# A change to a kernel

A Trainium2 kernel in Tile for eight cores. Each change is traced through the code before it is run; then its result is given, and at the end why.

## The inputs

From the reference program:

~~~python
kernel_name = 'mk_seq_postln_d2_jaxref_r8_9afc93'
~~~

The reference program's inputs, by name, type and shape, before any split over the cores:

~~~text
L0_attn_hidden_states: bfloat16 [4, 512, 256]
L0_attn_w_qkv: bfloat16 [256, 768]
L0_attn_b_qkv: bfloat16 [768]
L0_attn_w_out: bfloat16 [256, 256]
L0_attn_b_out: bfloat16 [256]
L0_ffn_amp_w: bfloat16 [256, 256]
L0_ffn_amp_b: bfloat16 [256]
L0_ffn_ph_w: bfloat16 [256, 256]
L0_ffn_ph_b: bfloat16 [256]
L0_ffn_ent_w: bfloat16 [2, 256, 1024]
L0_ffn_ent_b: bfloat16 [2, 1024]
L0_ffn_ent_pw: bfloat16 [2, 1024, 256]
L0_ffn_ent_pb: bfloat16 [2, 256]
L0_ffn_path_w: bfloat16 [2, 2, 256, 256]
L0_ffn_path_b: bfloat16 [2, 2, 256]
L0_ffn_phase: bfloat16 [2, 2, 256]
L0_ffn_ln3_g: bfloat16 [2, 256]
L0_ffn_ln3_b: bfloat16 [2, 256]
L0_ffn_ln4_g: bfloat16 [2, 256]
L0_ffn_ln4_b: bfloat16 [2, 256]
L1_attn_cos: bfloat16 [512, 16]
L1_attn_sin: bfloat16 [512, 16]
L1_attn_Wq: bfloat16 [256, 256]
L1_attn_Wk: bfloat16 [256, 256]
L1_attn_Wv: bfloat16 [256, 256]
L1_attn_Wo: bfloat16 [256, 256]
L1_ffn_W1: bfloat16 [6, 1024, 256]
L1_ffn_B1: bfloat16 [6, 1024]
L1_ffn_W2: bfloat16 [6, 256, 1024]
L1_ffn_B2: bfloat16 [6, 256]
L1_ffn_LN_G: bfloat16 [5, 256]
L1_ffn_LN_B: bfloat16 [5, 256]
~~~

## The kernel

This version passes the check below. Parts that the changes do not touch are left out, as marked.

~~~python
import math
import numpy as np
import ml_dtypes
import concourse.tile as tile
import concourse.bass as bass
from concourse import mybir
AF = mybir.ActivationFunctionType
OP = mybir.AluOpType
BF = mybir.dt.bfloat16
F32 = mybir.dt.float32
I32 = mybir.dt.int32
AX = mybir.AxisListType
def input_shard_spec():
    return {"L0_attn_hidden_states": (("core_a", "core_b"), None, None)}
def _tables():
# ... lines 16 to 24 left out
        for half in range(2):
# ... lines 26 to 47 left out
    ident = np.eye(128)
# ... lines 49 to 51 left out
    hsel = np.zeros((128, 8))
    for h in range(8):
        hsel[16 * h:16 * h + 16, h] = 1.0
    e0 = np.zeros((128, 256))
    e0[0] = 1.0
    cst = np.concatenate([ident, bd, hsel, e0], axis=1)
# ... lines 58 to 61 left out
def kernel(tc, ins, outs):
    nc = tc.nc
    T = _tables()
    tbl = {k: nc.inline_tensor(v, name="tbl_" + k) for k, v in T.items()}
    out = outs[0]
    I = {k: v for k, v in ins.items()}
    from contextlib import ExitStack
    with ExitStack() as es:
# ... lines 70 to 72 left out
        def C(shape, name, dt=BF):
            return cpool.tile(shape, dt, name=name)
        def W(shape, tag, dt=BF, bufs=2):
            return wpool.tile(shape, dt, name=tag, tag=tag, bufs=bufs)
        def PA(name, shape=(128, 512), dt=F32):
            return psum.tile(list(shape), dt, name=name, tag="A", bufs=4)
        def PB(name, shape=(128, 512), dt=F32):
            return psum.tile(list(shape), dt, name=name, tag="B", bufs=2)
        alt = [0]
        def PD(name, shape=(128, 512), dt=F32):
            return psum.tile(list(shape), dt, name=name, tag="D", bufs=1)
        def PX(name, shape=(128, 512), dt=F32):
            return psum.tile(list(shape), dt, name=name, tag="C", bufs=1)
        def PC(name, shape=(128, 512), dt=F32):
            alt[0] += 1
            return PD(name, shape, dt) if alt[0] % 2 else PX(name, shape, dt)
        pid_sp = nc.sync.partition_id()
        hb_sp = pid_sp % 2
        pid_v = nc.vector.partition_id()
        hb_v = pid_v % 2
        x = I["L0_attn_hidden_states"]
        xT = C([128, 2, 512], "xT")
# ... lines 95 to 104 stand in the diff
        e0 = cst[:, 264:520]
        tk = C([128, 512], "tk")
        nc.sync.dma_start(out=tk[:], in_=tbl["tk"][:, :])
        tq = C([128, 256], "tq")
        nc.sync.dma_start(out=tq[:], in_=tbl["tq"][bass.ds(hb_sp * 128, 128), :])
        msk = C([128, 2, 64], "msk")
        nc.sync.dma_start(out=msk[:], in_=tbl["mask"][bass.ds(hb_sp * 128, 128), :].rearrange("p (a b) -> p a b", b=64))
        warm = C([128, 272], "warm")
        nc.vector.memset(warm[:], 0.0)
        wact = C([128, 2], "wact", F32)
        nc.vector.memset(wact[:], 0.0)
        wqa = C([128, 2, 16, 32], "wqa")
        wka = C([128, 2, 16, 32], "wka")
# ... lines 118 to 121 left out
        va = C([128, 4, 16, 17], "va")
        nc.gpsimd.memset(va[:, :, :, 16:17], 1.0)
        nc.gpsimd.memset(wb[0:1, 0, :, 28:29], 1.0)
        def augment(eng, dk, dq, src):
            n = dk.shape[1]
            rep = lambda d, lo, w: src[:, :, lo:lo + w].unsqueeze(2).to_broadcast([d.shape[0], n, 2, w])
            swp = dk[:, :, 20:28].rearrange("p n (r c) -> p n r c", r=2)
            eng.tensor_copy(out=dk[:, :, 0:12], in_=src[:, :, 20:32])
            eng.tensor_copy(out=dk[:, :, 12:20].rearrange("p n (r c) -> p n r c", r=2), in_=rep(dk, 16, 4))
            eng.tensor_copy(out=swp[:, :, :, 0:2], in_=rep(dk, 18, 2))
            eng.tensor_copy(out=swp[:, :, :, 2:4], in_=rep(dk, 16, 2))
            eng.tensor_copy(out=dq[:, :, 0:12], in_=src[:, :, 4:16])
# ... lines 134 to 142 stand in the diff
            nonlocal r0
            nc.gpsimd.dma_start(out=rows[r0:r0 + n, :], in_=ap)
            R[key] = r0
            r0 += n
        bvap = I["L0_attn_b_qkv"].rearrange("(a h c) -> a h c", a=2, h=8)[:, :, 32:48]
# ... lines 148 to 154 stand in the diff
        addrows("amp_b", I["L0_ffn_amp_b"].rearrange("(a p) -> a p", p=128), 2)
        addrows("ph_b", I["L0_ffn_ph_b"].rearrange("(a p) -> a p", p=128), 2)
        for nm in ("ln3_g", "ln3_b", "ln4_g", "ln4_b"):
            addrows(nm, I["L0_ffn_" + nm].rearrange("l (a p) -> (l a) p", p=128), 4)
        rws = C([128, 5, 256], "rws")
        nc.gpsimd.memset(rws[:], 0.0)
        entpb = C([1, 2, 256], "entpb")
        nc.gpsimd.dma_start(out=entpb[:], in_=I["L0_ffn_ent_pb"][None, :, :])
        addrows("LN_G", I["L1_ffn_LN_G"].rearrange("l (a p) -> (l a) p", p=128), 10)
        addrows("LN_B", I["L1_ffn_LN_B"].rearrange("l (a p) -> (l a) p", p=128), 10)
        addrows("B1", I["L1_ffn_B1"].rearrange("i (t p) -> (i t) p", p=128), 48)
        addrows("B2", I["L1_ffn_B2"].rearrange("i (t p) -> (i t) p", p=128), 12)
        def load_w(key, kt, n, eng=nc.sync, ap=None):
            t = C([128, kt, n], "w_" + key)
            a = I[key] if ap is None else ap
            eng.dma_start(out=t[:], in_=a.rearrange("(k p) f -> p k f", p=128))
# ... lines 171 to 175 left out
        wout = load_w("L0_attn_w_out", 2, 256)
        ampw = load_w("L0_ffn_amp_w", 2, 256)
        phw = load_w("L0_ffn_ph_w", 2, 256)
        entT, entp = [], []
        pathT = [[None, None], [None, None]]
        for l in range(2):
# ... lines 182 to 184 left out
            entp.append(t)
            for p in range(2):
                pathT[l][p] = load_wT(f"path{l}{p}", I["L0_ffn_path_w"][l, p], 2, 256)
        wq1 = load_wT("q1", I["L1_attn_Wq"], 2, 256)
        wk1 = load_wT("k1", I["L1_attn_Wk"], 2, 256)
        wv1 = load_wT("v1", I["L1_attn_Wv"], 2, 256)
        wo1 = load_wT("o1", I["L1_attn_Wo"], 2, 256)
        w1T, w2T = [], []
        for i in range(6):
            w1T.append(load_wT(f"f1_{i}", I["L1_ffn_W1"][i], 2, 1024))
            w2T.append(load_wT(f"f2_{i}", I["L1_ffn_W2"][i], 8, 256))
        mhalf = C([128, 1], "mhalf", F32)
        nc.vector.memset(mhalf[:], -0.5)
        negone = C([128, 1], "negone", F32)
        nc.vector.memset(negone[:], -1.0)
        stats = []
        for i in range(4):
            st = C([128, 9], f"stat{i}", F32)
# ... lines 203 to 218 stand in the diff
            for k in range(2):
                nc.tensor.matmul(pv[:], xT[:, k, 128 * kb:128 * kb + 128], wqkv[:, k, :].rearrange("p (h c) -> p h c", c=48)[:, :, 32:48], start=(k == 0), stop=(k == 1))
            nc.scalar.copy(out=va[:, kb, :, 0:16], in_=pv[:].rearrange("p (h c) -> p h c", c=16))
        kT = C([128, 4, 512], "kT")
        qT = C([128, 4, 256], "qT")
        bcol = C([128, 8], "bcol", F32)
        def qk(t):
            pk = PX("pk")
            if t == 0:
                pbias = PA("pbias", (128, 8))
                for u in range(8):
                    nc.tensor.matmul(pbias[:, u:u + 1], wb[:, u // 4, 4 * (u % 4):4 * (u % 4) + 4, :].rearrange("p h c -> p (h c)"), e0[:, 0:1], start=True, stop=True)
                nc.vector.tensor_copy(out=bcol[:], in_=pbias[:])
            for k in range(2):
                nc.tensor.matmul(pk[:], wka[:, k, 4 * t:4 * t + 4, :].rearrange("p h c -> p (h c)"), xT[:, k, :], start=(k == 0), stop=(k == 1))
            pq = PD("pq", (128, 256))
            for k in range(2):
                nc.tensor.matmul(pq[:], wqa[:, k, 4 * t:4 * t + 4, :].rearrange("p h c -> p (h c)"), xqT[:, k, :], start=(k == 0), stop=(k == 1))
            nc.vector.scalar_tensor_tensor(out=kT[:, t, :], in0=pk[:], scalar=bcol[:, t:t + 1], in1=tk[:], op0=OP.add, op1=OP.mult)
            nc.vector.scalar_tensor_tensor(out=qT[:, t, :], in0=pq[:], scalar=bcol[:, 4 + t:5 + t], in1=tq[:], op0=OP.add, op1=OP.mult)
        def attention(po, fill):
            groups = [("A", 0, 0), ("A", 0, 1), ("A", 1, 0), ("A", 1, 1), ("A", 2, 0), ("A", 2, 1), ("A", 3, 0), ("B", 0), ("A", 3, 1), ("B", 1)]
            ps, pt = {}, {}
            def mm(o, j, t, kb):
                return lambda: nc.tensor.matmul(o, kT[32 * j:32 * j + 32, t, 128 * kb:128 * kb + 128], qT[32 * j:32 * j + 32, t, 0:256 - 64 * kb], start=True, stop=True, tile_position=(32 * j, 0))
            def scores(g):
# ... lines 245 to 247 left out
                for u in range(2):
                    if g[0] == "A":
                        j = 2 * g[2] + u
                        for kb, lo, n in ((0, 0, 256), (1, 256, 192), (3, 448, 64)):
                            todo[u].append(mm(tiles[u][:, lo:lo + n], j, g[1], kb))
                    else:
                        j = 2 * g[1] + u
                        for t in range(4):
                            todo[u].append(mm(tiles[u][:, 128 * t:128 * t + 128], j, t, 2))
                for a, b in zip(*todo):
                    a()
                    b()
            def exps(g):
                p = W([128, 2, 512], "p" + g[0], bufs=4 if g[0] == "A" else 2)
                pt[g] = p
                for u in range(2):
# ... lines 264 to 286 stand in the diff
            def edge(tt, first):
                nc.tensor.matmul(po[tt][:], warm[:, 0:128], warm[:].rearrange("p (h c) -> p h c", c=17), start=first, stop=not first)
            edge(0, True)
            edge(1, True)
            scores(groups[0])
            fill(-1)
            for i, g in enumerate(groups):
                exps(g)
                if i + 1 < len(groups):
                    scores(groups[i + 1])
                if i:
                    pv(groups[i - 1])
                fill(i)
# ... lines 300 to 336 stand in the diff
                nc.tensor.matmul(pc0[:], colb[:, R["bv"] + k:R["bv"] + k + 1], wout[:, k, :], start=(k == 0), stop=False)
            for k in range(2):
# ... lines 339 to 362 stand in the diff
                    nc.tensor.matmul(pw[:, 128 * ft:128 * ft + 128], pbm[:, i:i + 1], ident, start=(p == 0), stop=(p == 1))
            nc.vector.tensor_copy(out=rws[0:1, 3 + l, :], in_=pw[:])
        po = [PB("po0", (128, 16, 17)), PB("po1", (128, 16, 17))]
        qk(0)
        def fill(i):
            if i == -1:
# ... lines 369 to 385 stand in the diff
        def resid(py, zT, tt, stop=False):
            for k in range(2):
                nc.tensor.matmul(py[:, 128 * k:128 * k + 128], zT[:, k, 128 * tt:128 * tt + 128], ident, start=False, stop=stop and k == 1)
        def lin(py, zT, w, tt, start=False, stop=True):
            for k in range(2):
                nc.tensor.matmul(py[:, 0:256], zT[:, k, 128 * tt:128 * tt + 128], w[:, k, :], start=start and k == 0, stop=stop and k == 1)
        lnc = [0]
        def ln_stats(py):
            st = stats[lnc[0] % 4]
            lnc[0] += 1
            nc.vector.bn_stats(st[:, 0:6], py[:, 0:256])
            mv = W([128, 2], "mv", F32, 4)
            nc.vector.bn_aggr(mv[:], st[:])
            rs = W([128, 1], "rs", F32, 4)
            nc.gpsimd.tensor_tensor(rs[:], mv[:, 1:2], mhalf[:], OP.pow)
            return mv, rs
        def ln_final(py, dst):
            mv, rs = ln_stats(py)
            nc.vector.tensor_scalar(dst, py[:, 0:256], mv[:, 0:1], rs[:], OP.subtract, OP.mult)
        def ln_T(py, dstT, g=None, b=None, both_v=False):
            mv, rs = ln_stats(py)
            yc = W([128, 256], "yc", bufs=3)
            nc.vector.tensor_scalar(yc[:], py[:, 0:256], mv[:, 0:1], None, OP.subtract)
            dg = W([128, 128], "dg", bufs=3)
            nc.vector.tensor_scalar(dg[:], ident, rs[:], None, OP.mult)
            pt = PC("pt", (128, 2, 128))
            for k in range(2):
                nc.tensor.matmul(pt[:, k, :], yc[:, 128 * k:128 * k + 128], dg[:], start=True, stop=True)
            if g is None:
                nc.scalar.copy(out=dstT, in_=pt[:])
            else:
                for k in range(2):
                    if k == 0 and not both_v:
                        nc.scalar.activation(dstT[:, k, :], pt[:, k, :], AF.Identity, bias=b[k], scale=g[k])
                    else:
                        nc.vector.tensor_scalar(dstT[:, k, :], pt[:, k, :], g[k], b[k], OP.mult, OP.add)
        def transp(xn, dstT):
            pt = PC("ptb", (128, 2, 128), BF)
# ... lines 424 to 593 stand in the diff
~~~

## The check

Each version is built for the chip and then run in the instruction-level simulator with its race detector on. The run must end, and the outputs must be finite and agree with the reference within bounds. A version can fail by a data race, a semaphore race, a deadlock, NaN or inf, wrong values, a read of memory that it has not written, or a refusal by the build. The simulator fills memory that was never written with NaN and refuses most reads of bytes that still belong to an earlier tile. Tile gives a tile its slot at its first write; tiles of one tag take their slots in the order in which the code first writes them, while other ready work may be reordered; a deadlock over slots is found when the kernel is built.

## Change 1, to the kernel above

~~~diff
--- before.py
+++ after.py
@@ -95,10 +95,13 @@
         nc.sync.dma_start(out=xT[:], in_=x[0, :, :], transpose=True)
         wqkv = C([128, 2, 768], "wqkv")
         nc.scalar.dma_start(out=wqkv[:], in_=I["L0_attn_w_qkv"].rearrange("(k p) f -> p k f", p=128))
+        rows3 = C([32, 128], "rows3")
+        nc.vector.memset(rows3[:], 0.0)
+        nc.gpsimd.dma_start(out=rows3[0:8, :], in_=I["L0_ffn_phase"].rearrange("l p (a f) -> (l p a) f", f=128))
         bq = C([1, 768], "bq")
         nc.gpsimd.dma_start(out=bq[:], in_=I["L0_attn_b_qkv"][None, :])
         cst = C([128, 520], "cst")
-        nc.scalar.dma_start(out=cst[:], in_=tbl["cst"][:, :])
+        nc.sync.dma_start(out=cst[:], in_=tbl["cst"][:, :])
         ident = cst[:, 0:128]
         bdm = cst[:, 128:256]
         hsel = cst[:, 256:264]
@@ -134,9 +137,7 @@
             eng.tensor_copy(out=dq[:, :, 12:28].rearrange("p n (r c) -> p n r c", r=4), in_=src[:, :, 0:4].unsqueeze(2).to_broadcast([dq.shape[0], n, 4, 4]))
         augment(nc.gpsimd, wb[0:1, 0], wb[0:1, 1], bq[:].rearrange("p (h c) -> p h c", c=48))
         rows = C([128, 128], "rows")
-        rows3 = C([32, 128], "rows3")
         nc.gpsimd.memset(rows[:], 0.0)
-        nc.gpsimd.memset(rows3[:], 0.0)
         R = {}
         r0 = 0
         def addrows(key, ap, n):
@@ -148,7 +149,6 @@
         nc.gpsimd.dma_start(out=rows[0:2, :].rearrange("a (h c) -> a h c", c=16), in_=bvap)
         R["bv"] = 0
         r0 = 2
-        nc.gpsimd.dma_start(out=rows3[0:8, :], in_=I["L0_ffn_phase"].rearrange("l p (a f) -> (l p a) f", f=128))
         nc.gpsimd.dma_start(out=rows3[8:16, :], in_=I["L0_ffn_path_b"].rearrange("l p (a f) -> (l p a) f", f=128))
         addrows("ent_b", I["L0_ffn_ent_b"].rearrange("l (a p) -> (l a) p", p=128), 16)
         addrows("b_out", I["L0_attn_b_out"].rearrange("(a p) -> a p", p=128), 2)
@@ -203,16 +203,45 @@
             nc.vector.memset(st[:, 6:8], 0.0)
             nc.vector.memset(st[:, 8:9], 256e-5)
             stats.append(st)
-        ALL = {mybir.EngineType.PE, mybir.EngineType.Activation, mybir.EngineType.DVE}
+        cols = C([128, 160], "cols", F32)
+        ph0 = C([128, 16], "ph0", F32)
+        ph1 = C([128, 8], "ph1", F32)
+        modc = C([128, 8], "modc", F32)
+        pbm = C([128, 8], "pbm")
+        dgm = C([128, 8, 128], "dgm")
+        MAG = 12582912.0
+        SQ2 = math.sqrt(2.0)
+        def mod_angle():
+            pr = PD("pr3", (128, 32), BF)
+            nc.tensor.transpose(pr[:], rows3[:], ident[0:32, 0:32])
+            nc.vector.tensor_scalar(ph0[:], pr[:, 0:16], math.pi / 4, None, OP.add)
+            nc.vector.tensor_scalar(ph1[:], ph0[:, 0:8], 1.0 / (2 * math.pi), MAG, OP.mult, OP.add)
+            nc.vector.tensor_scalar(ph1[:], ph1[:], -MAG, -2 * math.pi, OP.add, OP.mult)
+            nc.vector.tensor_tensor(ph1[:], ph0[:, 0:8], ph1[:], OP.add)
+            nc.vector.tensor_scalar(ph1[:], ph1[:], 3.141592, -3.141592, OP.min, OP.max)
+        def mod_sin():
+            nc.scalar.activation(modc[:], ph1[:], AF.Sin)
+            nc.scalar.activation(wact[:, 1:2], wact[:, 0:1], AF.Exp)
+        def mod_rest():
+            pr = PD("pr4", (128, 32), BF)
+            nc.tensor.transpose(pr[:], rows3[:], ident[0:32, 0:32])
+            nc.vector.tensor_copy(out=cols[:, 128:160], in_=pr[:])
+            nc.vector.tensor_scalar(modc[:], modc[:], SQ2, None, OP.mult)
+            nc.vector.tensor_tensor(pbm[:], modc[:], cols[:, 136:144], OP.mult)
+            for i in range(8):
+                nc.gpsimd.tensor_scalar(dgm[:, i, :], ident, modc[:, i:i + 1], None, OP.mult)
+        ALL = {mybir.EngineType.PE, mybir.EngineType.Activation, mybir.EngineType.DVE, mybir.EngineType.Pool}
         man = ExitStack()
         man.enter_context(tc.manual_schedule(engines=ALL))
         pwm = PD("pwm", (128, 256))
         for i in range(18):
             nc.tensor.matmul(pwm[:], warm[:, 0:128], warm[:, 0:256], start=True, stop=True)
-        nc.scalar.activation(wact[:, 1:2], wact[:, 0:1], AF.Exp)
+        nc.scalar.activation(wact[:, 1:2], wact[:, 0:1], AF.Silu)
         xqT = C([128, 2, 256], "xqT")
         for i, t in enumerate((3, 2, 1, 0)):
             nc.vector.tensor_copy(out=xqT[:, :, 64 * i:64 * i + 64], in_=xT[:, :, bass.ds(hb_v * 64 + 128 * t, 64)])
+        mod_angle()
+        mod_sin()
         augment(nc.vector, wka[:].rearrange("p k h c -> p (k h) c"), wqa[:].rearrange("p k h c -> p (k h) c"), wqkv[:].rearrange("p k (h c) -> p (k h) c", c=48))
         for kb in range(4):
             pv = PA("pv", (128, 256))
@@ -264,23 +293,25 @@
                     nc.scalar.activation(p[:, u, :], ps[g][u][:], AF.Exp)
                 if g[0] == "A":
                     nc.vector.tensor_tensor(p[:, :, 192:256], p[:, :, 192:256], msk[:], OP.mult)
-                    for u in range(2):
-                        nc.vector.tensor_tensor(p[:, u, 384:512], p[:, u, 384:512], msk[:].rearrange("p a b -> p (a b)"), OP.mult)
+                    pp = p[:, :, 384:512].rearrange("p u (a b) -> p u a b", a=2)
+                    nc.vector.tensor_tensor(pp, pp, msk[:].unsqueeze(1).to_broadcast([128, 2, 2, 64]), OP.mult)
                 else:
                     for u in range(2):
                         pp = p[:, u, :].rearrange("p (t c) -> p t c", t=4)[:, :, 64:128]
                         nc.vector.tensor_tensor(pp, pp, msk[:, 0:1, :].to_broadcast([128, 4, 64]), OP.mult)
             def pv(g):
                 p = pt[g]
-                for u in range(2):
-                    if g[0] == "A":
-                        h = 4 * g[1] + 2 * g[2] + u
+                if g[0] == "A":
+                    hs = [4 * g[1] + 2 * g[2] + u for u in range(2)]
+                    for u, h in enumerate(hs):
+                        nc.tensor.matmul(po[0][0:64, h, :], p[:, u, 448:512], va[:, 3, h, :], start=False, stop=False)
+                        nc.tensor.matmul(po[1][0:64, h, :], p[:, u, 384:448], va[:, 1, h, :], start=False, stop=False)
+                    for u, h in enumerate(hs):
                         nc.tensor.matmul(po[0][:, h, :], p[:, u, 0:128], va[:, 0, h, :], start=False, stop=False)
                         nc.tensor.matmul(po[0][:, h, :], p[:, u, 256:384], va[:, 1, h, :], start=False, stop=False)
-                        nc.tensor.matmul(po[0][0:64, h, :], p[:, u, 448:512], va[:, 3, h, :], start=False, stop=False)
-                        nc.tensor.matmul(po[1][0:64, h, :], p[:, u, 384:448], va[:, 1, h, :], start=False, stop=False)
                         nc.tensor.matmul(po[1][:, h, :], p[:, u, 128:256], va[:, 0, h, :], start=False, stop=False)
-                    else:
+                else:
+                    for u in range(2):
                         for t in range(4):
                             h = 4 * t + 2 * g[1] + u
                             nc.tensor.matmul(po[0][:, h, :], p[:, u, 128 * t:128 * t + 128], va[:, 2, h, :], start=False, stop=False)
@@ -300,37 +331,16 @@
             edge(1, False)
             pv(groups[-1])
             edge(0, False)
-        cols = C([128, 160], "cols", F32)
         colb = C([128, 64], "colb")
         hampb = C([128, 2], "hampb", F32)
-        ph0 = C([128, 8], "ph0", F32)
-        ph1 = C([128, 8], "ph1", F32)
-        modc = C([128, 8], "modc", F32)
-        pbm = C([128, 8], "pbm")
-        dgm = C([128, 8, 128], "dgm")
-        MAG = 12582912.0
-        SQ2 = math.sqrt(2.0)
         def col(key, i=0):
             return cols[:, R[key] + i:R[key] + i + 1]
         def prep_cols():
-            pr = PD("pr", (128, 160), BF)
+            pr = PD("pr", (128, 128), BF)
             nc.tensor.transpose(pr[:, 0:128], rows[:], ident)
-            nc.tensor.transpose(pr[:, 128:160], rows3[:], ident[0:32, 0:32])
-            nc.vector.tensor_copy(out=cols[:], in_=pr[:])
+            nc.vector.tensor_copy(out=cols[:, 0:128], in_=pr[:])
             nc.vector.tensor_copy(out=colb[:], in_=pr[:, 0:64])
             nc.vector.tensor_scalar(hampb[:], cols[:, R["amp_b"]:R["amp_b"] + 2], 0.5, None, OP.mult)
-            nc.vector.tensor_scalar(ph0[:], cols[:, 128:136], math.pi / 4, None, OP.add)
-            nc.vector.tensor_scalar(ph1[:], ph0[:], 1.0 / (2 * math.pi), MAG, OP.mult, OP.add)
-            nc.vector.tensor_scalar(ph1[:], ph1[:], -MAG, -2 * math.pi, OP.add, OP.mult)
-            nc.vector.tensor_tensor(ph0[:], ph0[:], ph1[:], OP.add)
-            nc.vector.tensor_scalar(ph0[:], ph0[:], 3.141592, -3.141592, OP.min, OP.max)
-        def prep_mod():
-            nc.scalar.activation(wact[:, 1:2], wact[:, 0:1], AF.Silu)
-            nc.scalar.activation(modc[:], ph0[:], AF.Sin)
-            nc.vector.tensor_scalar(modc[:], modc[:], SQ2, None, OP.mult)
-            nc.vector.tensor_tensor(pbm[:], modc[:], cols[:, 136:144], OP.mult)
-            for i in range(8):
-                nc.gpsimd.tensor_scalar(dgm[:, i, :], ident, modc[:, i:i + 1], None, OP.mult)
         def prep_row0():
             pc0 = PD("pc0", (1, 256))
             for k in range(2):
@@ -339,24 +349,31 @@
                 nc.tensor.matmul(pc0[:, 128 * k:128 * k + 128], colb[:, R["b_out"] + k:R["b_out"] + k + 1], ident, start=False, stop=(k == 1))
             nc.vector.tensor_copy(out=rws[0:1, 0, :], in_=pc0[:])
         weff, wpath = [C([128, 2, 256], f"we{l}") for l in range(2)], [C([128, 2, 256], f"wp{l}") for l in range(2)]
-        def prep_ent(l, dt):
-            pw = PD("pw", (128, 256))
-            for k in range(8):
+        pws = {}
+        def prep_ent(l, dt, lo=0, hi=8):
+            if lo == 0:
+                pws["e"] = PD("pw", (128, 256))
+            pw = pws["e"]
+            for k in range(lo, hi):
                 nc.tensor.matmul(pw[:], entT[l][:, k, 128 * dt:128 * dt + 128], entp[l][:, k, :], start=(k == 0), stop=(k == 7))
-            nc.vector.tensor_copy(out=weff[l][:, dt, :], in_=pw[:])
-        def prep_entb(l):
-            pw = PD("pwb", (1, 256))
-            for k in range(8):
+            if hi == 8:
+                nc.scalar.copy(out=weff[l][:, dt, :], in_=pw[:])
+        def prep_entb(l, lo=0, hi=8):
+            if lo == 0:
+                pws["b"] = PD("pwb", (1, 256))
+            pw = pws["b"]
+            for k in range(lo, hi):
                 nc.tensor.matmul(pw[:], colb[:, R["ent_b"] + 8 * l + k:R["ent_b"] + 8 * l + k + 1], entp[l][:, k, :], start=(k == 0), stop=(k == 7))
-            nc.vector.tensor_tensor(rws[0:1, 1 + l, :], pw[:], entpb[:, l, :], OP.add)
+            if hi == 8:
+                nc.vector.tensor_tensor(rws[0:1, 1 + l, :], pw[:], entpb[:, l, :], OP.add)
         def prep_path(l):
             pm = PD("pm", (128, 2, 256))
             for ct in range(2):
                 for ft in range(2):
                     for p in range(2):
                         nc.tensor.matmul(pm[:, ct, 128 * ft:128 * ft + 128], pathT[l][p][:, ft, 128 * ct:128 * ct + 128], dgm[:, 4 * l + 2 * p + ft, :], start=(p == 0), stop=(p == 1))
-            nc.vector.tensor_copy(out=wpath[l][:], in_=pm[:])
-            pw = PD("pwb", (1, 256))
+            nc.scalar.copy(out=wpath[l][:], in_=pm[:])
+            pw = PD("pwc", (1, 256))
             for ft in range(2):
                 for p in range(2):
                     i = 4 * l + 2 * p + ft
@@ -369,17 +386,21 @@
                 qk(1)
             elif i == 0:
                 qk(2)
-            elif i == 2:
+            elif i == 1:
                 qk(3)
+            elif i == 3:
+                prep_cols()
             elif i == 4:
-                prep_cols()
+                prep_row0()
+                mod_rest()
             elif i == 5:
-                prep_row0()
-            elif i in (6, 7):
-                prep_ent(0, i - 6)
+                prep_entb(0, 0, 4)
+            elif i == 6:
+                prep_entb(0, 4, 8)
+            elif i == 7:
+                prep_path(0)
         attention(po, fill)
-        prep_mod()
-        man.close()
+        nc.scalar.activation(wact[:, 1:2], wact[:, 0:1], AF.Silu)
         def bias_row(py, lhs, row):
             nc.tensor.matmul(py[:, 0:256], lhs, row, start=True, stop=False)
         e0m = e0[:, 0:128]
@@ -424,170 +445,241 @@
             for k in range(2):
                 nc.tensor.transpose(pt[:, k, :], xn[:, 128 * k:128 * k + 128], ident)
             nc.scalar.copy(out=dstT, in_=pt[:])
-        with tc.manual_schedule(engines={mybir.EngineType.Pool}):
-            x1T = C([128, 2, 256], "x1T")
+        def together(gens, fillers=()):
+            gens = list(gens)
+            fillers = list(fillers)
+            while gens:
+                for g in list(gens):
+                    if next(g, "end") == "end":
+                        gens.remove(g)
+                if fillers:
+                    f = fillers.pop(0)
+                    if f is not None:
+                        f()
+            for f in fillers:
+                if f is not None:
+                    f()
+        def ln_gen(py, dstT, g=None, b=None):
+            st = stats[lnc[0] % 4]
+            lnc[0] += 1
+            nc.vector.bn_stats(st[:, 0:6], py[:, 0:256])
+            mv = W([128, 2], "mv", F32, 4)
+            nc.vector.bn_aggr(mv[:], st[:])
+            rs = W([128, 1], "rs", F32, 4)
+            nc.gpsimd.tensor_tensor(rs[:], mv[:, 1:2], mhalf[:], OP.pow)
+            yield
+            yc = W([128, 256], "yc", bufs=3)
+            nc.vector.tensor_scalar(yc[:], py[:, 0:256], mv[:, 0:1], None, OP.subtract)
+            yield
+            dg = W([128, 128], "dg", bufs=3)
+            nc.vector.tensor_scalar(dg[:], ident, rs[:], None, OP.mult)
+            pt = PC("pt", (128, 2, 128))
+            for k in range(2):
+                nc.tensor.matmul(pt[:, k, :], yc[:, 128 * k:128 * k + 128], dg[:], start=True, stop=True)
+            yield
+            if g is None:
+                nc.scalar.copy(out=dstT, in_=pt[:])
+            else:
+                nc.scalar.activation(dstT[:, 0, :], pt[:, 0, :], AF.Identity, bias=b[0], scale=g[0])
+                nc.vector.tensor_scalar(dstT[:, 1, :], pt[:, 1, :], g[1], b[1], OP.mult, OP.add)
+            yield
+        x1T = C([128, 2, 256], "x1T")
+        def out_proj(tt):
+            py = PB2("py", (128, 256))
+            bias_row(py, e0m, rws[:, 0, :])
+            resid(py, xqT, tt)
+            rec = W([128, 16, 1], "rec", F32)
+            nc.vector.reciprocal(rec[:], po[tt][:, :, 16:17])
+            o = W([128, 16, 16], "o")
+            nc.vector.tensor_tensor(o[:], po[tt][:, :, 0:16], rec[:].to_broadcast([128, 16, 16]), OP.mult)
+            yield
+            of = o[:].rearrange("p h c -> p (h c)")
+            pt = PC("ptb", (128, 2, 128), BF)
+            for k in range(2):
+                nc.tensor.transpose(pt[:, k, :], of[:, 128 * k:128 * k + 128], ident)
+            oT = W([128, 2, 128], "oT")
+            nc.scalar.copy(out=oT[:], in_=pt[:])
+            yield
+            lin(py, oT, wout, 0)
+            yield from ln_gen(py, x1T[:, :, 128 * tt:128 * tt + 128])
+        def PB2(name, shape):
+            return PA(name, shape)
+        ent = lambda l, dt: (lambda: prep_ent(l, dt))
+        together([out_proj(1), out_proj(0)], [None, None, ent(0, 0), None, None, None])
+        hT = C([128, 2, 256], "hT0")
+        def gates(f):
+            pp = PA("pp", (128, 256))
+            for k in range(2):
+                nc.tensor.matmul(pp[:], phw[:, k, 128 * f:128 * f + 128], x1T[:, k, :], start=(k == 0), stop=(k == 1))
+            th = W([128, 256], "th", F32)
+            nc.scalar.activation(th[:], pp[:], AF.Tanh, bias=col("ph_b", f))
+            wr = W([128, 256], "wr", F32)
+            nc.vector.tensor_scalar(wr[:], th[:], 0.75, -2.0, OP.is_gt, OP.mult)
+            nc.vector.scalar_tensor_tensor(out=wr[:], in0=th[:], scalar=0.25, in1=wr[:], op0=OP.add, op1=OP.add)
+            yield
+            pa = PA("pa", (128, 256))
+            for k in range(2):
+                nc.tensor.matmul(pa[:], ampw[:, k, 128 * f:128 * f + 128], x1T[:, k, :], start=(k == 0), stop=(k == 1))
+            u = W([128, 256], "u")
+            nc.scalar.activation(u[:], pa[:], AF.Tanh, bias=hampb[:, f:f + 1], scale=0.5)
+            yield
+            sn = W([128, 256], "sn")
+            nc.scalar.activation(sn[:], wr[:], AF.Sin, scale=3.141592)
+            nc.vector.tensor_scalar(u[:], u[:], 1.0, SQ2 / 2, OP.add, OP.mult)
+            yield
+            nc.vector.tensor_tensor(hT[:, f, :], u[:], sn[:], OP.mult)
+            yield
+        together([gates(0), gates(1)], [None, ent(0, 1)])
+        def ffn_stage(tt, l, stage, src, dst):
+            key = "ln3" if stage == 0 else "ln4"
+            py = PB("py", (128, 256))
+            bias_row(py, e0m, rws[:, 1 + l + 2 * stage, :])
+            resid(py, src, tt)
+            lin(py, src, weff[l] if stage == 0 else wpath[l], tt)
+            yield from ln_gen(py, dst[:, :, 128 * tt:128 * tt + 128], [col(key + "_g", 2 * l + k) for k in range(2)], [col(key + "_b", 2 * l + k) for k in range(2)])
+        work = {
+            (0, 0): [ent(1, 0)],
+            (0, 1): [ent(1, 1)],
+            (1, 0): [lambda: prep_path(1)],
+            (1, 1): [],
+        }
+        work[(0, 0)].append(lambda: prep_entb(1, 0, 4))
+        work[(0, 1)].append(lambda: prep_entb(1, 4, 8))
+        for l in range(2):
+            for stage in range(2):
+                nT = C([128, 2, 256], f"hT{l}_{stage}")
+                together([ffn_stage(tt, l, stage, hT, nT) for tt in range(2)], work[(l, stage)])
+                hT = nT
+        x2T = C([128, 2, 256], "x2T")
+        def ln2(tt):
+            py = PB("py", (128, 256))
+            for k in range(2):
+                nc.tensor.matmul(py[:, 128 * k:128 * k + 128], hT[:, k, 128 * tt:128 * tt + 128], ident, start=True, stop=False)
+                nc.tensor.matmul(py[:, 128 * k:128 * k + 128], x1T[:, k, 128 * tt:128 * tt + 128], ident, start=False, stop=True)
+            yield from ln_gen(py, x2T[:, :, 128 * tt:128 * tt + 128])
+        nc.scalar.activation(wact[:, 1:2], wact[:, 0:1], AF.Exp)
+        v1 = W([128, 2, 2, 129], "v1", bufs=1)
+        nc.gpsimd.memset(v1[:, :, :, 128:129], 1.0)
+        together([ln2(0), ln2(1)])
+        def elu1(dst, p, n):
+            ex = W([128, n], "ex", F32)
+            nc.scalar.activation(ex[:], p, AF.Exp, bias=negone[:])
+            nc.vector.scalar_tensor_tensor(out=dst, in0=ex[:], scalar=1.0, in1=p, op0=OP.min, op1=OP.max)
+        pkv = [PB("pkv0", (128, 129)), PB("pkv1", (128, 129))]
+        k1 = W([128, 2, 256], "k1", bufs=1)
+        for tt in range(2):
+            pk = PA("pk1", (128, 256))
+            nc.tensor.matmul(pk[:], e0m, e0, start=True, stop=False)
+            lin(pk, x2T, wk1, tt)
+            elu1(k1[:, tt, :], pk[:], 256)
+        for tt in range(2):
+            pv = PC("pv1", (128, 256))
+            lin(pv, x2T, wv1, tt, start=True)
+            nc.scalar.copy(out=v1[:, tt, :, 0:128], in_=pv[:].rearrange("p (a b) -> p a b", a=2))
+        for half in range(2):
             for tt in range(2):
-                rec = W([128, 16, 1], "rec", F32)
-                nc.vector.reciprocal(rec[:], po[tt][:, :, 16:17])
-                o = W([128, 16, 16], "o")
-                nc.vector.tensor_tensor(o[:], po[tt][:, :, 0:16], rec[:].to_broadcast([128, 16, 16]), OP.mult)
-                oT = W([128, 2, 128], "oT")
-                transp(o[:].rearrange("p h c -> p (h c)"), oT[:])
+                nc.tensor.matmul(pkv[half][:], k1[:, tt, 128 * half:128 * half + 128], v1[:, tt, half, :], start=(tt == 0), stop=(tt == 1))
+        kvl = C([128, 2, 129], "kvl")
+        for half in range(2):
+            nc.vector.tensor_tensor(kvl[:, half, 0:128], pkv[half][:, 0:128], bdm, OP.mult)
+            nc.vector.tensor_copy(out=kvl[:, half, 128:129], in_=pkv[half][:, 128:129])
+        every = C([128, 8, 258], "every")
+        with tc.collective(replica_groups=[list(range(8))], shared_outs=[every[:]], sems=1) as cc:
+            (recv,) = cc.sems
+            cc.remote_dma_broadcast_einops(every[:], kvl[:].rearrange("p a b -> p (a b)"), remote_sem=recv, repeat="R p f -> S p R f")
+            cc.wait_inc(recv, 16, acquire=[every[:]])
+        q1T = C([128, 2, 256], "q1T")
+        for f in range(2):
+            pq = PA("pq1", (128, 256))
+            nc.tensor.matmul(pq[:], e0m, e0, start=True, stop=False)
+            for k in range(2):
+                nc.tensor.matmul(pq[:], wq1[:, k, 128 * f:128 * f + 128], x2T[:, k, :], start=False, stop=(k == 1))
+            elu1(q1T[:, f, :], pq[:], 256)
+        kvs = C([128, 2, 136], "kvs")
+        ksum = W([128, 2, 1], "ksum", F32, 1)
+        ev = every[:].rearrange("p (a b) f -> p a b f", b=2)
+        pr_v = pid_v // 2
+        ea = ev[:, bass.ds(pr_v, 1), 0, :].rearrange("p o (a b) -> p (o a) b", a=2)
+        eb = ev[:, bass.ds(pr_v, 1), 1, :].rearrange("p o (a b) -> p (o a) b", a=2)
+        nc.vector.tensor_tensor(kvs[:, :, 0:128], ea[:, :, 0:128], eb[:, :, 0:128], OP.add)
+        nc.vector.tensor_tensor(ksum[:], ea[:, :, 128:129], eb[:, :, 128:129], OP.add)
+        for half in range(2):
+            nc.vector.tensor_scalar(kvs[:, half, 128:136], hsel, ksum[:, half, :], None, OP.mult)
+        x3T = C([128, 2, 256], "x3T")
+        def lin_out(tt):
+            pn = PA("pn", (128, 2, 136))
+            for half in range(2):
+                nc.tensor.matmul(pn[:, half, :], q1T[:, half, 128 * tt:128 * tt + 128], kvs[:, half, :], start=True, stop=True)
+            rec = W([128, 16, 1], "rec", F32)
+            den = W([128, 2, 8], "den", F32)
+            nc.vector.tensor_scalar(den[:], pn[:, :, 128:136], 1e-6, None, OP.add)
+            nc.vector.reciprocal(rec[:].rearrange("p (a h) o -> p a (h o)", a=2), den[:])
+            o = W([128, 2, 8, 16], "o1")
+            nc.vector.tensor_tensor(o[:], pn[:, :, 0:128].rearrange("p a (h c) -> p a h c", c=16), rec[:].rearrange("p (a h) o -> p a h o", a=2).to_broadcast([128, 2, 8, 16]), OP.mult)
+            yield
+            py = PB("py", (128, 256))
+            for k in range(2):
+                nc.tensor.matmul(py[:, 128 * k:128 * k + 128], x2T[:, k, 128 * tt:128 * tt + 128], ident, start=(k == 0), stop=False)
+            of = o[:].rearrange("p a h c -> p (a h c)")
+            pt = PC("ptb", (128, 2, 128), BF)
+            for k in range(2):
+                nc.tensor.transpose(pt[:, k, :], of[:, 128 * k:128 * k + 128], ident)
+            oT = W([128, 2, 128], "oT")
+            nc.scalar.copy(out=oT[:], in_=pt[:])
+            yield
+            for k in range(2):
+                nc.tensor.matmul(py[:], oT[:, k, :], wo1[:, k, :], start=False, stop=(k == 1))
+            yield from ln_gen(py, x3T[:, :, 128 * tt:128 * tt + 128])
+        nc.scalar.activation(wact[:, 1:2], wact[:, 0:1], AF.Gelu)
+        together([lin_out(0), lin_out(1)])
+        man.close()
+        psched = ExitStack()
+        psched.enter_context(tc.manual_schedule(engines={mybir.EngineType.Pool}))
+        def add_b2(z, i, tt):
+            r = W([128, 2, 128], f"xr{tt}")
+            for k in range(2):
+                nc.vector.tensor_scalar(r[:, k, :], z[:, k, :], col("B2", 2 * i + k), None, OP.add)
+            return r
+        zT = [x3T[:, :, 0:128], x3T[:, :, 128:256]]
+        x3v = [x3T[:, :, 0:128], x3T[:, :, 128:256]]
+        zR = [add_b2(zT[tt], 0, tt) for tt in range(2)]
+        allx = [C([128, 8, 256], f"allx{tt}") for tt in range(2)]
+        for i in range(6):
+            for tt in range(2):
+                z = zT[tt]
+                hid = W([128, 8, 128], "hid", bufs=4)
                 py = PB("py", (128, 256))
-                bias_row(py, e0m, rws[:, 0, :])
-                resid(py, xqT, tt)
-                lin(py, oT, wout, 0)
-                ln_T(py, x1T[:, :, 128 * tt:128 * tt + 128])
-            prep_entb(0)
-            prep_path(0)
-            prep_ent(1, 0)
-            prep_ent(1, 1)
-            prep_entb(1)
-            prep_path(1)
-            hT = C([128, 2, 256], "hT0")
-            for f in range(2):
-                pa = PA("pa", (128, 256))
-                pp = PA("pp", (128, 256))
+                for b in range(4):
+                    ph = PA("ph", (128, 2, 128))
+                    for t in range(2):
+                        for k in range(2):
+                            nc.tensor.matmul(ph[:, t, :], w1T[i][:, k, 256 * b + 128 * t:256 * b + 128 * t + 128], z[:, k, :], start=(k == 0), stop=(k == 1))
+                    for t in range(2):
+                        nc.scalar.activation(hid[:, 2 * b + t, :], ph[:, t, :], AF.Gelu, bias=col("B1", 8 * i + 2 * b + t))
+                for t in range(8):
+                    nc.tensor.matmul(py[:], hid[:, t, :], w2T[i][:, t, :], start=(t == 0), stop=False)
+                zr = zR[tt]
                 for k in range(2):
-                    nc.tensor.matmul(pa[:], ampw[:, k, 128 * f:128 * f + 128], x1T[:, k, :], start=(k == 0), stop=(k == 1))
-                for k in range(2):
-                    nc.tensor.matmul(pp[:], phw[:, k, 128 * f:128 * f + 128], x1T[:, k, :], start=(k == 0), stop=(k == 1))
-                u = W([128, 256], "u")
-                nc.scalar.activation(u[:], pa[:], AF.Tanh, bias=hampb[:, f:f + 1], scale=0.5)
-                th = W([128, 256], "th", F32)
-                nc.scalar.activation(th[:], pp[:], AF.Tanh, bias=col("ph_b", f))
-                wr = W([128, 256], "wr", F32)
-                nc.vector.tensor_scalar(wr[:], th[:], 0.75, -2.0, OP.is_gt, OP.mult)
-                nc.vector.scalar_tensor_tensor(out=wr[:], in0=th[:], scalar=0.25, in1=wr[:], op0=OP.add, op1=OP.add)
-                sn = W([128, 256], "sn")
-                nc.scalar.activation(sn[:], wr[:], AF.Sin, scale=3.141592)
-                nc.vector.tensor_scalar(u[:], u[:], 1.0, SQ2 / 2, OP.add, OP.mult)
-                nc.vector.tensor_tensor(hT[:, f, :], u[:], sn[:], OP.mult)
-            for l in range(2):
-                for stage in range(2):
-                    nT = C([128, 2, 256], f"hT{l}_{stage}")
-                    key = "ln3" if stage == 0 else "ln4"
-                    for tt in range(2):
-                        py = PB("py", (128, 256))
-                        bias_row(py, e0m, rws[:, 1 + l + 2 * stage, :])
-                        resid(py, hT, tt)
-                        lin(py, hT, weff[l] if stage == 0 else wpath[l], tt)
-                        ln_T(py, nT[:, :, 128 * tt:128 * tt + 128], [col(key + "_g", 2 * l + k) for k in range(2)], [col(key + "_b", 2 * l + k) for k in range(2)])
-                    hT = nT
-            x2T = C([128, 2, 256], "x2T")
-            for tt in range(2):
-                py = PB("py", (128, 256))
-                for k in range(2):
-                    nc.tensor.matmul(py[:, 128 * k:128 * k + 128], hT[:, k, 128 * tt:128 * tt + 128], ident, start=True, stop=False)
-                    nc.tensor.matmul(py[:, 128 * k:128 * k + 128], x1T[:, k, 128 * tt:128 * tt + 128], ident, start=False, stop=True)
-                ln_T(py, x2T[:, :, 128 * tt:128 * tt + 128])
-            def elu1(dst, p, n):
-                ex = W([128, n], "ex", F32)
-                nc.scalar.activation(ex[:], p, AF.Exp, bias=negone[:])
-                nc.vector.scalar_tensor_tensor(out=dst, in0=ex[:], scalar=1.0, in1=p, op0=OP.min, op1=OP.max)
-            pkv = [PB("pkv0", (128, 129)), PB("pkv1", (128, 129))]
-            k1 = W([128, 2, 256], "k1", bufs=1)
-            v1 = W([128, 2, 2, 129], "v1", bufs=1)
-            nc.gpsimd.memset(v1[:, :, :, 128:129], 1.0)
-            for tt in range(2):
-                pk = PA("pk1", (128, 256))
-                nc.tensor.matmul(pk[:], e0m, e0, start=True, stop=False)
-                lin(pk, x2T, wk1, tt)
-                elu1(k1[:, tt, :], pk[:], 256)
-                pv = PC("pv1", (128, 256))
-                lin(pv, x2T, wv1, tt, start=True)
-                nc.scalar.copy(out=v1[:, tt, :, 0:128], in_=pv[:].rearrange("p (a b) -> p a b", a=2))
-            for half in range(2):
-                for tt in range(2):
-                    nc.tensor.matmul(pkv[half][:], k1[:, tt, 128 * half:128 * half + 128], v1[:, tt, half, :], start=(tt == 0), stop=(tt == 1))
-            kvl = C([128, 2, 129], "kvl")
-            for half in range(2):
-                nc.vector.tensor_tensor(kvl[:, half, 0:128], pkv[half][:, 0:128], bdm, OP.mult)
-                nc.vector.tensor_copy(out=kvl[:, half, 128:129], in_=pkv[half][:, 128:129])
-            every = C([128, 8, 258], "every")
-            with tc.collective(replica_groups=[list(range(8))], shared_outs=[every[:]], sems=1) as cc:
-                (recv,) = cc.sems
-                cc.remote_dma_broadcast_einops(every[:], kvl[:].rearrange("p a b -> p (a b)"), remote_sem=recv, repeat="R p f -> S p R f")
-                cc.wait_inc(recv, 16, acquire=[every[:]])
-            q1T = C([128, 2, 256], "q1T")
-            for f in range(2):
-                pq = PA("pq1", (128, 256))
-                nc.tensor.matmul(pq[:], e0m, e0, start=True, stop=False)
-                for k in range(2):
-                    nc.tensor.matmul(pq[:], wq1[:, k, 128 * f:128 * f + 128], x2T[:, k, :], start=False, stop=(k == 1))
-                elu1(q1T[:, f, :], pq[:], 256)
-            kvs = C([128, 2, 136], "kvs")
-            ksum = W([128, 2, 1], "ksum", F32, 1)
-            ev = every[:].rearrange("p (a b) f -> p a b f", b=2)
-            pr_v = pid_v // 2
-            e0 = ev[:, bass.ds(pr_v, 1), 0, :].rearrange("p o (a b) -> p (o a) b", a=2)
-            e1 = ev[:, bass.ds(pr_v, 1), 1, :].rearrange("p o (a b) -> p (o a) b", a=2)
-            nc.vector.tensor_tensor(kvs[:, :, 0:128], e0[:, :, 0:128], e1[:, :, 0:128], OP.add)
-            nc.vector.tensor_tensor(ksum[:], e0[:, :, 128:129], e1[:, :, 128:129], OP.add)
-            for half in range(2):
-                nc.vector.tensor_scalar(kvs[:, half, 128:136], hsel, ksum[:, half, :], None, OP.mult)
-            x3T = C([128, 2, 256], "x3T")
-            for tt in range(2):
-                pn = PA("pn", (128, 2, 136))
-                for half in range(2):
-                    nc.tensor.matmul(pn[:, half, :], q1T[:, half, 128 * tt:128 * tt + 128], kvs[:, half, :], start=True, stop=True)
-                rec = W([128, 16, 1], "rec", F32)
-                den = W([128, 2, 8], "den", F32)
-                nc.vector.tensor_scalar(den[:], pn[:, :, 128:136], 1e-6, None, OP.add)
-                nc.vector.reciprocal(rec[:].rearrange("p (a h) o -> p a (h o)", a=2), den[:])
-                o = W([128, 16, 16], "o")
-                for half in range(2):
-                    nc.vector.tensor_tensor(o[:, 8 * half:8 * half + 8, :], pn[:, half, 0:128].rearrange("p (h c) -> p h c", c=16), rec[:, 8 * half:8 * half + 8, :].to_broadcast([128, 8, 16]), OP.mult)
-                oT = W([128, 2, 128], "oT")
-                transp(o[:].rearrange("p h c -> p (h c)"), oT[:])
-                py = PB("py", (128, 256))
-                for k in range(2):
-                    nc.tensor.matmul(py[:], oT[:, k, :], wo1[:, k, :], start=(k == 0), stop=False)
-                resid(py, x2T, tt, stop=True)
-                ln_T(py, x3T[:, :, 128 * tt:128 * tt + 128])
-            def add_b2(z, i, tt):
-                r = W([128, 2, 128], f"xr{tt}")
-                for k in range(2):
-                    nc.vector.tensor_scalar(r[:, k, :], z[:, k, :], col("B2", 2 * i + k), None, OP.add)
-                return r
-            zT = [x3T[:, :, 0:128], x3T[:, :, 128:256]]
-            x3v = [x3T[:, :, 0:128], x3T[:, :, 128:256]]
-            zR = [add_b2(zT[tt], 0, tt) for tt in range(2)]
-            allx = [C([128, 8, 256], f"allx{tt}") for tt in range(2)]
-            for i in range(6):
-                for tt in range(2):
-                    z = zT[tt]
-                    hid = W([128, 8, 128], "hid", bufs=4)
-                    py = PB("py", (128, 256))
-                    for b in range(4):
-                        ph = PA("ph", (128, 2, 128))
-                        for t in range(2):
-                            for k in range(2):
-                                nc.tensor.matmul(ph[:, t, :], w1T[i][:, k, 256 * b + 128 * t:256 * b + 128 * t + 128], z[:, k, :], start=(k == 0), stop=(k == 1))
-                        for t in range(2):
-                            nc.scalar.activation(hid[:, 2 * b + t, :], ph[:, t, :], AF.Gelu, bias=col("B1", 8 * i + 2 * b + t))
-                    for t in range(8):
-                        nc.tensor.matmul(py[:], hid[:, t, :], w2T[i][:, t, :], start=(t == 0), stop=False)
-                    zr = zR[tt]
-                    for k in range(2):
-                        if i == 5:
-                            nc.tensor.matmul(py[:, 128 * k:128 * k + 128], x3v[tt][:, k, :], ident, start=False, stop=False)
-                        nc.tensor.matmul(py[:, 128 * k:128 * k + 128], zr[:, k, :], ident, start=False, stop=(k == 1))
-                    if i < 5:
-                        zt = W([128, 2, 128], f"zt{tt}")
-                        ln_T(py, zt[:], [col("LN_G", 2 * i + k) for k in range(2)], [col("LN_B", 2 * i + k) for k in range(2)], both_v=True)
-                        zT[tt] = zt[:]
-                        zR[tt] = add_b2(zt, i + 1, tt)
-                    else:
-                        mine = C([128, 256], f"mine{tt}")
-                        ln_final(py, mine[:])
-                        with tc.collective(replica_groups=[list(range(8))], shared_outs=[allx[tt][:]], sems=1) as cc:
-                            (recv,) = cc.sems
-                            cc.remote_dma_broadcast_einops(allx[tt][:], mine[:], remote_sem=recv, repeat="R p f -> S p R f")
-                            cc.wait_inc(recv, 16, acquire=[allx[tt][:]])
-                        for half in range(2):
-                            tl = 3 - 2 * tt - half
-                            src = allx[tt][64 * half:64 * half + 64].rearrange("p (b h) f -> p b h f", h=2)
-                            dst = out[:, 128 * tl:128 * tl + 128, :].rearrange("b (h p) f -> p b h f", h=2)
-                            for b in range(4):
-                                nc.sync.dma_start(out=dst[:, b], in_=src[:, b])
+                    if i == 5:
+                        nc.tensor.matmul(py[:, 128 * k:128 * k + 128], x3v[tt][:, k, :], ident, start=False, stop=False)
+                    nc.tensor.matmul(py[:, 128 * k:128 * k + 128], zr[:, k, :], ident, start=False, stop=(k == 1))
+                if i < 5:
+                    zt = W([128, 2, 128], f"zt{tt}")
+                    ln_T(py, zt[:], [col("LN_G", 2 * i + k) for k in range(2)], [col("LN_B", 2 * i + k) for k in range(2)], both_v=True)
+                    zT[tt] = zt[:]
+                    zR[tt] = add_b2(zt, i + 1, tt)
+                else:
+                    mine = C([128, 256], f"mine{tt}")
+                    ln_final(py, mine[:])
+                    with tc.collective(replica_groups=[list(range(8))], shared_outs=[allx[tt][:]], sems=1) as cc:
+                        (recv,) = cc.sems
+                        cc.remote_dma_broadcast_einops(allx[tt][:], mine[:], remote_sem=recv, repeat="R p f -> S p R f")
+                        cc.wait_inc(recv, 16, acquire=[allx[tt][:]])
+                    eng = (nc.sync, nc.scalar)
+                    for half in range(2):
+                        tl = 3 - 2 * tt - half
+                        src = allx[tt][64 * half:64 * half + 64].rearrange("p (b h) f -> p b h f", h=2)
+                        dst = out[:, 128 * tl:128 * tl + 128, :].rearrange("b (h p) f -> p b h f", h=2)
+                        for h in range(2):
+                            eng[h].dma_start(out=dst[:, :, h], in_=src[:, :, h])
+        psched.close()
~~~

### Trace

1. The diff, in order.
 - Loads: `rows3` is allocated earlier, zeroed on DVE, its rows 0:8 loaded earlier; the `cst` load moves to the sync queue; the old memset and load of `rows3` go.
 - `prep_mod` splits into `mod_angle`, `mod_sin`, `mod_rest`, which use PSUM tag D tiles `pr3` and `pr4`; `ph0` grows to 16 columns.
 - `ALL` gains Pool; the warm activation becomes Silu; `mod_angle` and `mod_sin` run before `augment`.
 - `exps`: one masked product over both heads. `pv`: the 64-row matmuls come first.
 - `prep_cols` loses the `rows3` half; `prep_ent` and `prep_entb` take `lo`, `hi` and keep an open PSUM tile in `pws`; two evacuations move to ACT; `fill` is re-dealt.
 - `man.close()` moves from after attention to after `lin_out`.
 - The middle of the kernel becomes generators run by `together`, with fillers; tags A, B, C, D are all touched. `work` deals the layer fillers.
 - `e0`/`e1` become `ea`/`eb`; `o1` is a new tag; output DMAs are split over sync and scalar.

2. `rows3`: `nc.vector.memset(rows3[:], 0.0)` covers [32,128], then DMAs write rows 0:8 and 8:16. `mod_angle` transposes all of `rows3`. Rows 16:32 hold zeros, so nothing unwritten is read. Both DMAs stand earlier in the code than the transpose, so Tile's tracking orders it behind them. Closed. Sine range: `ph0[:, 0:8]` is read with `ph1` to reduce the angle and is clamped to ±3.141592; columns 8:16 of `ph0` are not used again. `modc` is written by `mod_sin` on ACT and scaled in `mod_rest`, while `cols[:, 128:160]` is copied from `pr4` before `cols[:, 136:144]` is read. Closed.

3. Is the new masked product legal? `pp` is [128,2,2,64], a view of columns 384:512 for both heads. The mask is [128,2,64] broadcast along `u`. Shapes agree and both lie in SBUF. Columns 384:448 take mask row 0 and 448:512 take row 1, as in the removed loop. Closed.

4. Does the new order in `pv` break accumulation? `edge(0, True)` and `edge(1, True)` write zeros over all 272 columns with start set, before any `pv`. The Trainium skill (PSUM) says a matmul without `first_mm` adds where the bit is set. All 272 columns over 128 partitions are set, so the order of adds is free. Closed.

5. Tag D through attention, `bufs=1`. Its tiles: `pwm`, `pr3`, four `pq`, `pr` (i=3), `pc0` and `pr4` (i=4), `pwb` (i=5 to 6), `pm` and `pwc` (i=7). The split `prep_entb(0, 0, 4)` at i=5 leaves `pwb` open. Is any D tile first written before i=6? Between `fill(5)` and `fill(6)` come `exps(groups[6])`, `scores(groups[7])` and `pv(groups[5])`. `pv` writes only `po`; the lines of `scores` that allocate its tiles are left out, and nothing printed puts them in D. Then `fill(6)` runs k=4..7 and the DVE add. By the printed lines this open tile closes in time.

6. `together([out_proj(1), out_proj(0)], [None, None, ent(0, 0), ...])`. Round 1 takes two A tiles `py`. Round 2 takes two `ptb` through `PC`, one in D and one in C, each copied by ACT in the same trip. Round 3 does `lin` and the statistics, then `ent(0, 0)` opens D, runs k=0..7 and copies by ACT in one call. Round 4 is `yc`; round 5 takes two `pt`, one in D, free once that ACT copy is done. B still holds `po0` and `po1`, and `py` is in A. No cycle. `gates`: round 1 two `pp`, round 2 two `pa`, four A slots; `ent(0, 1)` in round 2 is whole. Closed.

7. The layer stages. `work[(0, 0)]` is `[ent(1, 0)]` with `prep_entb(1, 0, 4)` appended; `work[(0, 1)]` is `[ent(1, 1)]` with `prep_entb(1, 4, 8)` appended. The generators of one stage yield after statistics, after `yc`, after the `pt` matmuls, and after evacuation.
 - Stage (0,0), round 1: both `py` in B, statistics, then the filler `prep_ent(1, 0)`: D opened, k=0..7, copied by ACT. Complete.
 - Round 2: both `yc`, then the filler `prep_entb(1, 0, 4)`: `pws["b"] = PD("pwb", (1, 256))`, matmuls k=0..3. `hi` is 4, so `if hi == 8:` does not hold and nothing reads the tile. D is taken.
 - Round 3: tt=0 and tt=1 each execute `pt = PC("pt", (128, 2, 128))`. `return PD(name, shape, dt) if alt[0] % 2 else PX(name, shape, dt)` alternates on each call, so of two consecutive calls exactly one is a D tile.

8. Question: can that D `pt` get its slot? D has `bufs=1`. The slot is released when all accessors of `pwb` are done. Those still to come are matmuls k=4..7 of `prep_entb(1, 4, 8)` and the DVE `nc.vector.tensor_tensor(rws[0:1, 1 + l, :], pw[:], entpb[:, l, :], OP.add)`. They are traced in stage (0,1), round 2, later than the `pt` matmul.

9. Could PE run k=4..7 first? Here `man.enter_context(tc.manual_schedule(engines=ALL))` is still open, since `man.close()` now follows `together([lin_out(0), lin_out(1)])`, and `ALL` contains PE. PE therefore keeps the code's order: the `pt` matmul of stage (0,0) is ahead of k=4..7 in the same queue. It waits for `pwb`'s release, and the release waits for instructions behind it.

10. Could data flow alone break it anyway? Stage (0,1) uses `hT = nT`, which the `pt` evacuation of stage (0,0) fills; but k=4..7 read only `colb` and `entp`, so only the PE order holds them. A second instance stands in stage (0,1), round 1: `ent(1, 1)` opens another D tile `pw` before round 2 runs `prep_entb(1, 4, 8)`. So even if `PC` had chosen C for both `pt`, D would be requested while `pwb` is open. The alternation parity does not matter. In contrast, step 5's pair has no D tile between its halves.

11. Remaining places. `v1`: its ones column is set on Pool and the rest copied by ACT before the `pkv` matmuls. `ea`/`eb` read `every` after the collective's `wait_inc`. `e0` keeps its constant meaning, and `e0m` is its slice. `lin_out` starts `py` with k=0 only; k=1 writes other columns of the same bank, whose bits that start cleared, so it overwrites, as the Trainium skill (PSUM) describes. Output DMAs: `dst[:, :, h]` and `src[:, :, h]` match in shape, split on h. No fault.

12. Weighing. The only fault found is certain on every schedule: a one-slot PSUM tag is held by a half-finished accumulation whose second half is queued on PE behind matmuls that need the slot. Nothing in steps 2 to 6 fails earlier. The forecast is a deadlock over the slot of tag D, met when the kernel is built.

Verdict before the run: it deadlocks (chance of passing: 3 in 100).

### Result

The version deadlocked.

~~~text
concourse.bass_interp.DeadlockException: Deadlock detected!
Tile pt_791 (needed by I-792, InstMatmult from kernel.py::478) is waiting for a slot of tag 'D' of pool 'ps' (bufs=1); all of that tag's slots are held by pwb_784.
If the tiles on a line above must be live at the same time, raise bufs= for their tag or give some of them another tag.
Core 0, ins I-793, InstMatmult from kernel.py::478 deadlocked waiting for instruction I-792, InstMatmult from kernel.py::478 to start in instruction I-793
Core 0, ins I-797, InstMatmult from kernel.py::478 deadlocked waiting for instruction I-793, InstMatmult from kernel.py::478 to start in instruction I-797
Core 0, ins I-799, InstActivation from kernel.py::483 deadlocked waiting for instruction I-792, InstMatmult from kernel.py::478 to complete in instruction I-799
Core 0, ins I-799, InstActivation from kernel.py::483 deadlocked waiting for instruction I-793, InstMatmult from kernel.py::478 to complete in instruction I-799
Core 0, ins I-800, InstTensorScalarPtr from kernel.py::484 deadlocked waiting for instruction I-793, InstMatmult from kernel.py::478 to complete in instruction I-800
Core 0, ins I-800, InstTensorScalarPtr from kernel.py::484 deadlocked waiting for instruction I-799, InstActivation from kernel.py::483 to complete in instruction I-800
Core 0, ins I-801, InstActivation from kernel.py::483 deadlocked waiting for instruction I-799, InstActiva
~~~

## Trying a fix

Steps 7 to 10 found it: pt_791, needed by matmul I-792, waits for tag D's one slot, held by half-built pwb_784. The message is cut after I-801. A repair must finish pwb in one filler; moving its second half alone would displace ent(1, 1).

~~~diff
--- before.py
+++ after.py
@@ -544,6 +544,5 @@
             (1, 1): [],
         }
-        work[(0, 0)].append(lambda: prep_entb(1, 0, 4))
-        work[(0, 1)].append(lambda: prep_entb(1, 4, 8))
+        work[(0, 1)].append(lambda: prep_entb(1))
         for l in range(2):
             for stage in range(2):
~~~

In stage (0, 1) the filler after round 2 now issues k=0..7 and the DVE add before round 3 asks for D, so the release waits for nothing behind it. Row 2 of rws is ready before stage (1, 0) reads it. No tile is added. The remaining risk is a fault in ln2, the collective or lin_out that the build had not reached; their printed tile counts fit, so a pass is likely. Chance of passing: 87 in 100.

The patched version passed the check.

The pass confirms that finishing `pwb` in one filler removes the deadlock and that the stopped build hid no later fault that the check finds; the patched version was not run on a chip. The patch cures the fault and gives up only the split of `prep_entb(1)`. The try's "must finish pwb in one filler" is too strict: the message also names another tag, and by the printed lines no tile of tag A is first written in the layer stages, so `pwb` of layer 1 could stay split in tag A; that was not run. The try's "would displace ent(1, 1)" is false: the second half, run directly after the first in stage (0, 0)'s second filler, displaces nothing and would be another place to mend.

## Why change 1 failed

By Tile's release rule, a one-slot tag frees only after all accessors of its tile, and a manually scheduled engine keeps code order, so a half-built tile must be finished before the next first write of its tag. Before the change, `prep_entb(1)` ran k=0..7 and the add in one call, ahead of the layer stages, and `man.close()` had already ended the manual schedule of PE.

On a chip. The build stops while the instructions are being ordered, so no program exists and nothing reaches a chip.

The trace in hindsight. Steps 7 to 9 decided it: an open `pwb`, a D `pt` in the next round, and PE held in code order.

Step 1 is false in "`prep_mod` splits into `mod_angle`, `mod_sin`, `mod_rest`": the angle arithmetic of `mod_angle` came from `prep_cols`; `prep_mod` held the Silu, the Sin, the scaling and the `pbm` and `dgm` products. Step 2 is false in that `ph0[:, 0:8]` "is clamped": the new code writes the reduced angle to `ph1` and clamps `ph1`, which the Sin reads. The forecast depends on neither.

Step 5 rested on left-out lines of `scores`; the pass of the patched version, which keeps the split of `prep_entb(0)`, supports it. The second instance in step 10, `ent(1, 1)` opening D while `pwb` is open, was not run; the patch removes it too.

To carry over. When an accumulation in a one-slot PSUM tag is split over two fillers inside a manual schedule that includes PE, list every tile of that tag first written between the halves, counting alternating helpers such as `PC`.
